# A change to a kernel

A Trainium2 kernel in Tile for eight cores. Each change is traced through the code before it is run; then its result is given, and at the end why.

## The inputs

From the reference program:

~~~python
kernel_name = 'mk_adaln_ffn_d2_seqx_r4_91ae7b'
~~~

The reference program's inputs, by name, type and shape, before any split over the cores:

~~~text
x: bfloat16 [32, 64, 1024]
cond_128: bfloat16 [32, 128]
fside_S_0: bfloat16 [64]
L0_cond_weight: bfloat16 [64, 16, 9]
L0_cond_c_weight: bfloat16 [64, 128]
L0_ffn_W: bfloat16 [1024, 1024]
L0_ffn_b: bfloat16 [1024]
L0_ffn_A: bfloat16 [64, 1024]
L0_ffn_B: bfloat16 [1024, 64]
L0_ffn_gate_w: bfloat16 [4, 1024]
L0_ffn_gate_b: bfloat16 [4]
L1_cond_W0: bfloat16 [128, 128]
L1_cond_b0: bfloat16 [128]
L1_cond_W1: bfloat16 [128, 128]
L1_cond_b1: bfloat16 [128]
L1_cond_W2: bfloat16 [128, 8]
L1_cond_b2: bfloat16 [8]
L1_cond_weight: bfloat16 [8, 64, 64, 1]
L1_cond_bias_k: bfloat16 [8, 64]
L1_ffn_W_base: bfloat16 [1024, 1024]
L1_ffn_b_base: bfloat16 [1024]
L1_ffn_W_router: bfloat16 [8, 1024]
L1_ffn_b_router: bfloat16 [8]
L1_ffn_lora_A: bfloat16 [8, 1024, 16]
L1_ffn_lora_B: bfloat16 [8, 16, 1024]
~~~

## The kernel

This version passes the check below.

~~~python
from concourse import bass, mybir
from concourse.libnrt import (
    PhysicalAddress,
    get_dma_mask_from_physical,
    logical_to_physical_core_id,
)
from concourse.masks import make_identity
BF = mybir.dt.bfloat16
F32 = mybir.dt.float32
ALU = mybir.AluOpType
AF = mybir.ActivationFunctionType
ET = mybir.EngineType
AX = mybir.AxisListType
RANKS = ("core_a", "core_b", "hbm")
GROUP = [list(range(8))]
PIECES = [(0, 0, 2), (0, 2, 4), (0, 4, 6), (0, 6, 8), (1, 0, 2), (1, 2, 4), (1, 4, 6), (1, 6, 8)]
STORES = [(0, 0), (0, 1), (1, 0), (0, 2), (1, 1), (2, 0), (1, 2), (2, 1), (3, 0), (2, 2), (4, 0), (3, 1), (3, 2), (5, 0),
          (4, 1), (4, 2), (6, 0), (5, 1), (7, 0), (6, 1), (7, 1)]
SPLIT = [[(1, 4), (4, 8)]] * 5 + [[(1, 8)]] * 3
FIRST = [sum(len(x) for x in SPLIT[:p]) for p in range(9)]
E0 = 512 + 72
E1 = 512 + 136
def input_shard_spec():
    return {
        "x": (RANKS, None, None),
        "cond_128": (RANKS, None),
        "L0_ffn_W": (RANKS, None),
        "L0_ffn_b": (RANKS,),
        "L0_ffn_A": (RANKS, None),
        "L0_ffn_gate_w": (("core_a", "core_b"), None),
        "L0_ffn_B": (RANKS, None),
        "L1_ffn_W_base": (RANKS, None),
        "L1_ffn_lora_A": (RANKS, None, None),
        "L1_ffn_W_router": (RANKS, None),
    }
def kernel(tc, ins, outs):
    nc = tc.nc
    pid = nc.sync.partition_id()
    with (
        tc.sbuf_pool(name="sb", bufs=1) as sb,
        tc.psum_pool(name="acc", bufs=4) as pacc,
        tc.psum_pool(name="cv", bufs=2) as pcv,
        tc.psum_pool(name="sm", bufs=2) as psm,
        tc.manual_schedule(engines={ET.PE, ET.SP, ET.Activation, ET.DVE, ET.Pool}),
    ):
        def T(shape, dt, name):
            return sb.tile(shape, dt, name=name)
        X = T([128, 2, 1032], BF, "X")
        edge = T([128, 8, 16], BF, "edge")
        elast = T([16, 16, 4], BF, "elast")
        XT = T([128, 2, 8, 8, 16], BF, "XT")
        XK = T([128, 2, 8, 130], BF, "XK")
        w0s = T([128, 1024], BF, "w0s")
        w1s = T([128, 1024], BF, "w1s")
        cw = T([64, 144], BF, "cw")
        cwt = T([128, 128], BF, "cwt")
        cwp = T([128, 24, 16], BF, "cwp")
        vecs = T([128, 128], BF, "vecs")
        bvec = T([128, 128], BF, "bvec")
        bk = T([128, 64], BF, "bk")
        fs = T([1, 64], BF, "fs")
        AG = T([128, 1024], BF, "AG")
        Bs = T([128, 128], BF, "Bs")
        gb = T([128, 4], BF, "gb")
        hh1 = T([128, 128], BF, "hh1")
        att = T([128, 8, 64], BF, "att")
        ums = [T([128, 128], BF, f"um{t}") for t in range(2)]
        br = T([128, 8], BF, "br")
        b2 = T([4, 8], BF, "b2")
        m0 = T([128, 128], BF, "m0")
        m1 = T([128, 128], BF, "m1")
        m2 = T([128, 8], BF, "m2")
        wk = T([128, 4, 64], BF, "wk")
        lAs = T([128, 8, 16], BF, "lAs")
        Wrs = T([128, 8], BF, "Wrs")
        lB = T([128, 1024], BF, "lB")
        wkc = T([128, 4, 64], BF, "wkc")
        bb = T([128, 1024], BF, "bb")
        mine0 = [T([128, 512], BF, "mine00"), T([128, E0], BF, "mine01")]
        mine1 = [T([128, E1], BF, "mine10"), T([128, 512], BF, "mine11")]
        mineB = T([128, 128], BF, "mineB")
        evB = T([128, 8, 128], BF, "evB")
        ev0 = [T([128, 8, 512], BF, "ev00"), T([128, 8, E0], BF, "ev01")]
        ev1 = [T([128, 8, E1], BF, "ev10"), T([128, 8, 512], BF, "ev11")]
        h0T = [T([128, 8, 128], BF, f"h0T{t}") for t in range(2)]
        h1T = [T([128, 8, 128], BF, f"h1T{t}") for t in range(2)]
        x1 = [T([128, 1024], BF, f"x1{t}") for t in range(2)]
        x1b = [T([128, 1024], F32, f"x1b{t}") for t in range(2)]
        own = [T([128, 128 * (r1 - r0)], BF, f"own{i}") for i, (t, r0, r1) in enumerate(PIECES)]
        gats = [[T([128, hi - lo, 128 * (r1 - r0)], BF, f"gat{i}{lo}") for lo, hi in SPLIT[i]] for i, (t, r0, r1) in enumerate(PIECES)]
        xv = ins["x"].rearrange("(t b) c l -> t (b c) l", b=2)
        warm = T([128, 512], BF, "warm")
        nc.vector.memset(warm[:], 0.0)
        for z in (cwp[:], edge[:], X[:, :, 0:4], AG[:], vecs[:], mineB[64:128, :], cwt[64:128, :], Bs[:, 64:128], bvec[:], gb[:], br[:], bk[:]):
            nc.vector.memset(z, 0.0)
        def row(name):
            return ins[name][:].unsqueeze(0)
        nc.sync.dma_start(out=w0s[:], in_=ins["L0_ffn_W"][:, :])
        nc.sync.dma_start(out=cw[:], in_=ins["L0_cond_weight"].rearrange("o i k -> o (i k)"))
        nc.sync.dma_start(out=X[:, 0, 4:1028], in_=xv[0, :, :])
        nc.sync.dma_start(out=X[:, 1, 4:1028], in_=xv[1, :, :])
        nc.sync.dma_start(out=elast[:], in_=ins["x"].rearrange("n (g c) l -> (n g) c l", g=4)[:, :, 1020:1024])
        nc.sync.dma_start(out=Bs[:, 0:64], in_=ins["L0_ffn_B"][:, :])
        nc.sync.dma_start(out=AG[0:8, :], in_=ins["L0_ffn_A"][:, :])
        nc.sync.dma_start(out=cwt[0:64, :], in_=ins["L0_cond_c_weight"][:, :])
        nc.sync.dma_start(out=bvec[0:1, :], in_=row("L1_cond_b0"))
        nc.sync.dma_start(out=bvec[1:2, :], in_=row("L1_cond_b1"))
        nc.sync.dma_start(out=m0[:], in_=ins["L1_cond_W0"][:, :])
        nc.sync.dma_start(out=w1s[:], in_=ins["L1_ffn_W_base"][:, :])
        nc.sync.dma_start(out=lAs[:], in_=ins["L1_ffn_lora_A"].rearrange("e (p j) r -> p (e j) r", j=8))
        nc.sync.dma_start(out=Wrs[:], in_=ins["L1_ffn_W_router"].rearrange("e (p j) -> p (e j)", j=8))
        nc.sync.dma_start(out=gb[0:1, :], in_=row("L0_ffn_gate_b"))
        nc.sync.dma_start(out=bk[::16, :], in_=ins["L1_cond_bias_k"][:, :])
        ident = T([128, 128], BF, "ident")
        make_identity(nc, ident[:])
        ones = T([128, 128], BF, "ones")
        nc.vector.memset(ones[:], 1.0)
        gsc = T([1, 8], F32, "gsc")
        nc.scalar.activation(gsc[:], ones[0:1, 0:8], AF.Gelu)
        onef = T([128, 8], F32, "onef")
        nc.vector.memset(onef[:], 1.0)
        BD = T([128, 2, 128], BF, "BD")
        uT = T([128, 2, 128], BF, "uT")
        ki = T([128, 8], F32, "ki")
        I2 = T([128, 64], BF, "I2")
        shared = [evB[:], *[e[:] for e in ev0], *[e[:] for e in ev1], *[g[:] for gg in gats for g in gg]]
        with tc.collective(replica_groups=GROUP, shared_outs=shared, sems=6 + FIRST[-1]) as cc:
            sems = cc.sems
            sent = sems[-1]
            def share(dst, src, sem):
                inc = cc.remote_dma_broadcast_einops(dst[:], src[:], remote_sem=sem, repeat="R p f -> S p R f")
                cc.wait_inc(sem, inc, acquire=[dst[:]])
            rot = [0]
            def sm(shape, dt):
                rot[0] += 1
                return psm.tile(shape, dt, name="sm") if rot[0] % 2 else pcv.tile(shape, dt, name="cv")
            def acc1(shape=(128, 512)):
                return pacc.tile(list(shape), F32, name="acc")
            wps = psm.tile([128, 512], F32, name="sm")
            nc.gpsimd.dma_start(out=vecs[0:4, :], in_=ins["cond_128"][:, :])
            nc.gpsimd.dma_start(out=AG[8:9, :], in_=ins["L0_ffn_gate_w"][:, :])
            nc.gpsimd.dma_start(out=fs[:], in_=row("fside_S_0"))
            nc.gpsimd.dma_start(out=mineB[64:65, :], in_=row("L0_ffn_b"))
            def keep_warm(n):
                for _ in range(n):
                    nc.tensor.matmul(wps[:], lhsT=warm[:, 0:128], rhs=warm[:], start=True, stop=True)
            def flip(dst, src, n):
                nc.tensor.matmul(dst, lhsT=src, rhs=ident[:, 0:n], start=True, stop=True)
            def wtrans(src, dst, i, strided, eng):
                pt = sm([128, 4, 128], BF)
                for j in range(4):
                    jj = 4 * i + j
                    nc.tensor.transpose(pt[:, j, :], src[:, jj::8] if strided else src[:, jj * 128:(jj + 1) * 128], ident[:])
                eng(out=dst[i][:, 0:512], in_=pt[:].rearrange("p j o -> p (j o)"))
            def by_position(t):
                for h, eng in ((0, nc.vector.tensor_copy), (1, nc.scalar.copy)):
                    pt = pacc.tile([128, 4, 128], BF, name="acc")
                    for k in range(4):
                        p = 4 * h + k
                        nc.tensor.transpose(pt[:, k, :], X[:, t, p:p + 1024:8], ident[:])
                    eng(out=XT[:, t, :, 4 * h:4 * h + 4, :].rearrange("i k p c -> i p k c"), in_=pt[:].rearrange("i p (k c) -> i p k c", c=16))
            def by_block(t):
                for h, eng in ((0, nc.vector.tensor_copy), (1, nc.scalar.copy)):
                    pt = sm([128, 4, 128], BF)
                    for g in range(4):
                        nc.tensor.transpose(pt[:, g, :], XT[:, t, 4 * h + g, :, :].rearrange("i p c -> i (p c)"), ident[:])
                    eng(out=XK[:, t, 4 * h:4 * h + 4, 0:128], in_=pt[:])
            def conv_mm(t, q):
                ps = acc1((128, 4, 128))
                for k in range(8):
                    b, g = divmod(k, 4)
                    for i in range(2):
                        nc.tensor.matmul(
                            ps[:, :, b * 64 + g * 16:b * 64 + g * 16 + 16],
                            lhsT=XK[:, t, k, i:i + 128],
                            rhs=TW[:, i, 4 * q:4 * q + 4, 16 * g:16 * g + 16], start=(i == 0), stop=(i == 1))
                return ps
            def conv_ev(t, q, ps):
                nc.vector.tensor_tensor(
                    out=h0T[t][:, 4 * q:4 * q + 4, :], in0=ps[:],
                    in1=ctx[:, t * 128:(t + 1) * 128].unsqueeze(1).to_broadcast([128, 4, 128]), op=ALU.add)
            def ffn0_route(t, between=None):
                ps = psm.tile([128, 8, 9], F32, name="sm")
                for j in range(8):
                    nc.tensor.matmul(ps[:], lhsT=h0T[t][:, j, :], rhs=ev0[1][:, :, 512 + 9 * j:521 + 9 * j], start=(j == 0), stop=(j == 7))
                    if j == 0:
                        nc.tensor.matmul(ps[:, 0::2, 8], lhsT=ones[:], rhs=gb[:], start=False, stop=False)
                if between:
                    between()
                sc = T([128, 4], F32, f"sc{t}")
                M = T([128, 3], F32, f"M{t}")
                um = ums[t]
                nc.scalar.copy(out=um[:, 0:8], in_=ps[:, 0, 0:8])
                nc.vector.tensor_tensor_scan(out=sc[:], data0=onef[:, 0:4], data1=ps[:, 0::2, 8], initial=-3e38,
                                             op0=ALU.mult, op1=ALU.max)
                nc.vector.tensor_scalar(out=M[:], in0=sc[:, 0:3], scalar1=sc[:, 3:4], scalar2=None, op0=ALU.is_lt)
                for k, (a, b) in enumerate(((8, 16), (16, 32), (32, 64))):
                    nc.scalar.mul(out=um[:, a:b].rearrange("p (r i) -> p r i", i=8), in_=ps[:, a // 8:b // 8, 0:8], mul=M[:, k:k + 1])
                return um
            def ffn0_main(t, lo, hi, acc, hs=(0, 1)):
                for h in hs:
                    for j in range(lo, hi):
                        nc.tensor.matmul(acc[h][:], lhsT=h0T[t][:, j, :],
                                         rhs=ev0[j // 4][:, 4 * h:4 * h + 4, (j % 4) * 128:(j % 4) * 128 + 128],
                                         start=(j == 0), stop=False)
            def ffn0_u(t, um):
                pt = psm.tile([128, 128], BF, name="sm")
                nc.tensor.transpose(pt[:], um[:], ident[:])
                nc.scalar.copy(out=uT[:, t, :], in_=pt[:])
            def ffn0_fin(t, acc, hs=(0, 1)):
                for h in hs:
                    nc.tensor.matmul(acc[h][:], lhsT=uT[0:65, t, :], rhs=evB[0:65, 4 * h:4 * h + 4, :], start=False, stop=True)
            def ffn0_out(t, acc, hs=(0, 1)):
                for h in hs:
                    sl = slice(512 * h, 512 * h + 512)
                    nc.vector.tensor_tensor(out=x1[t][:, sl], in0=acc[h][:], in1=X[:, t, 4 + 512 * h:516 + 512 * h], op=ALU.add)
            def x1_bias(t):
                for h in range(2):
                    sl = slice(512 * h, 512 * h + 512)
                    nc.gpsimd.tensor_tensor(out=x1b[t][:, sl], in0=x1[t][:, sl], in1=bb[:, sl], op=ALU.add)
            def cond1(t):
                for q in range(2):
                    ps = pcv.tile([128, 4, 128], F32, name="cv")
                    for jq in range(4):
                        j = 4 * q + jq
                        nc.tensor.matmul(ps[:, jq, :], lhsT=x1[t][:, j::8], rhs=BD[:, t, :], start=True, stop=True)
                    nc.vector.tensor_tensor(
                        out=h1T[t][:, 4 * q:4 * q + 4, :], in0=ps[:],
                        in1=agb[:, t * 128:(t + 1) * 128].unsqueeze(1).to_broadcast([128, 4, 128]), op=ALU.add)
            def ffn1_route(t):
                ps = psm.tile([128, 8, 17], F32, name="sm")
                for j in range(8):
                    nc.tensor.matmul(ps[:], lhsT=h1T[t][:, j, :], rhs=ev1[0][:, :, 512 + 17 * j:529 + 17 * j], start=(j == 0), stop=(j == 7))
                    if j == 0:
                        nc.tensor.matmul(ps[:, :, 16], lhsT=ones[:], rhs=br[:], start=False, stop=False)
                zs = T([128, 8], F32, f"zs{t}")
                cs = T([128, 8], F32, f"cs{t}")
                tk = T([128, 8], F32, f"tk{t}")
                tau = T([128, 1], F32, f"tau{t}")
                wt = T([128, 8], F32, f"wt{t}")
                hg = T([128, 128], BF, f"hg{t}")
                nc.vector.max(out=zs[:], in_=ps[:, :, 16])
                nc.vector.tensor_tensor_scan(out=cs[:], data0=onef[:], data1=zs[:], initial=-1.0, op0=ALU.mult, op1=ALU.add)
                nc.vector.tensor_tensor_reduce(out=tk[:], in0=cs[:], in1=ki[:], scale=1.0, scalar=-3e38,
                                               op0=ALU.mult, op1=ALU.max, accum_out=tau[:])
                nc.vector.tensor_scalar(out=wt[:], in0=ps[:, :, 16], scalar1=tau[:], scalar2=0.0, op0=ALU.subtract, op1=ALU.max)
                nc.vector.tensor_tensor(out=hg[:].rearrange("p (e r) -> p e r", e=8), in0=ps[:, :, 0:16],
                                        in1=wt[:].unsqueeze(2).to_broadcast([128, 8, 16]), op=ALU.mult)
                return hg
            def hg_t(t, hg):
                hgT = T([128, 128], BF, f"hgT{t}")
                pt = psm.tile([128, 128], BF, name="sm")
                nc.tensor.transpose(pt[:], hg[:], ident[:])
                nc.scalar.copy(out=hgT[:], in_=pt[:])
                return hgT
            def ffn1_mm(p, lo, hi, acc):
                t, r0, r1 = PIECES[p]
                for j in range(lo, hi):
                    nc.tensor.matmul(acc[:, 0:(r1 - r0) * 128], lhsT=h1T[t][:, j, :],
                                     rhs=ev1[j // 4][:, r0:r1, (j % 4) * 128:(j % 4) * 128 + 128],
                                     start=(j == 0), stop=False)
            def ffn1_fin(p, acc, hgT):
                t, r0, r1 = PIECES[p]
                sl = slice(128 * r0, 128 * r1)
                n = (r1 - r0) * 128
                nc.tensor.matmul(acc[:, 0:n], lhsT=hgT[:], rhs=lB[:, sl], start=False, stop=True)
                nc.vector.tensor_tensor(out=own[p][:], in0=acc[:, 0:n], in1=x1b[t][:, sl], op=ALU.add)
                gather(p)
            def gather(p):
                for arm in tc.SwitchCoreId([ET.Pool]):
                    me = arm.logical % 8
                    phys = [logical_to_physical_core_id(arm.logical - me + r, arm.node_id_4, trn_type="TRN2") for r in range(8)]
                    masks = [get_dma_mask_from_physical(c, phys[0]) for c in phys]
                    pa = PhysicalAddress.from_phys(phys[0])
                    for i, (lo, hi) in enumerate(SPLIT[p]):
                        sem = sems[5 + FIRST[p] + i]
                        if lo <= me < hi:
                            cc.remote_dma(gats[p][i][:, me - lo, :], own[p][:], remote_sem=sem, pid=pa.pnc, routing_id=pa.rid,
                                          dma_engine_mask=masks[me], local_sem=sent)
                            if p == len(PIECES) - 1:
                                cc.wait_inc(sent, len(PIECES) * masks[me].bit_count(), acquire_for_writing=[o[:] for o in own],
                                            block_collective=True)
                        elif me == 0:
                            cc.wait_inc(sem, sum(m.bit_count() for m in masks[lo:hi]), acquire=[gats[p][i][:]])
            def load_last(h):
                sl = slice(512 * h, 512 * h + 512)
                nc.gpsimd.dma_start(out=bb[:, sl], in_=row("L1_ffn_b_base")[:, sl].to_broadcast([128, 512]))
                nc.gpsimd.dma_start(out=lB[:, sl], in_=ins["L1_ffn_lora_B"].rearrange("e r o -> (e r) o")[:, sl])
            keep_warm(5)
            TW = T([128, 2, 8, 64], BF, "TW")
            def bands(i):
                pt = sm([128, 8, 64], F32)
                for q in range(8):
                    flip(pt[:, q, :], cwp[:, 7 + 8 * i - q:15 + 8 * i - q, :].rearrange("o p c -> o (p c)"), 64)
                nc.scalar.copy(out=TW[:, i, :, :], in_=pt[:])
            nc.vector.tensor_copy(out=cwp[0:64, 7:16, :], in_=cw[:].rearrange("o (i k) -> o k i", k=9))
            wtrans(w0s, mine0, 0, True, nc.vector.tensor_copy)
            share(ev0[0], mine0[0], sems[0])
            bands(0)
            bands(1)
            nc.gpsimd.dma_start(out=m1[:], in_=ins["L1_cond_W1"][:, :])
            nc.gpsimd.dma_start(out=m2[:], in_=ins["L1_cond_W2"][:, :])
            nc.gpsimd.dma_start(out=b2[:], in_=row("L1_cond_b2").to_broadcast([4, 8]))
            for z in (hh1, att):
                nc.gpsimd.memset(z[:], 0.0)
            for um in ums:
                nc.gpsimd.memset(um[:, 64:128], 0.0)
                nc.gpsimd.memset(um[:, 64:65], 1.0)
            by_position(0)
            nc.vector.tensor_copy(out=edge[0:16, 0:4, :], in_=elast[:].rearrange("r c p -> r p c"))
            by_position(1)
            cwT = T([128, 64], BF, "cwT")
            cT = T([128, 4], BF, "cT")
            pt = sm([128, 512], F32)
            flip(pt[:, 128:256], Bs[:], 128)
            flip(pt[:, 16:80], cwt[:], 64)
            flip(pt[:, 80:84], vecs[:], 4)
            flip(pt[:, 0:16], edge[:].rearrange("r p c -> r (p c)"), 16)
            pa = acc1((128, 8, 9))
            for j in range(4):
                flip(pa[:, j, :], AG[:, j::8], 9)
            nc.vector.tensor_copy(out=cwT[:], in_=pt[:, 16:80])
            nc.vector.tensor_copy(out=cT[:], in_=pt[:, 80:84])
            nc.vector.tensor_copy(out=XK[:, :, :, 128], in_=pt[:, 0:16].rearrange("p (t k) -> p t k", t=2))
            nc.scalar.copy(out=mineB[0:64, :], in_=pt[0:64, 128:256])
            by_block(0)
            for j in range(4, 8):
                flip(pa[:, j, :], AG[:, j::8], 9)
            cp = T([128, 4, 64], BF, "cp")
            nc.vector.tensor_tensor(out=cp[:], in0=cwT[:].unsqueeze(1).to_broadcast([128, 4, 64]),
                                    in1=cT[:].unsqueeze(2).to_broadcast([128, 4, 64]), op=ALU.mult)
            nc.vector.tensor_tensor(out=cp[0:1, :, :], in0=cp[0:1, :, :], in1=fs[:].unsqueeze(1).to_broadcast([1, 4, 64]), op=ALU.add)
            by_block(1)
            pw = pacc.tile([128, 4, 128], BF, name="acc")
            for j in range(4):
                nc.tensor.transpose(pw[:, j, :], w0s[:, j + 4::8], ident[:])
            c00 = conv_mm(0, 0)
            ctx = T([128, 256], F32, "ctx")
            pc = sm([128, 4, 64], F32)
            nc.tensor.matmul(pc[:], lhsT=ones[:], rhs=cp[:], start=True, stop=True)
            nc.vector.tensor_copy(out=ctx[:], in_=pc[:].rearrange("p n o -> p (n o)"))
            nc.scalar.copy(out=mine0[1][:, 0:512], in_=pw[:].rearrange("p j o -> p (j o)"))
            nc.scalar.copy(out=mine0[1][:, 512:584], in_=pa[:].rearrange("p j r -> p (j r)"))
            share(ev0[1], mine0[1], sems[1])
            share(evB, mineB, sems[4])
            nc.gpsimd.dma_start(out=wk[:], in_=ins["L1_cond_weight"].rearrange("(j a) o i u -> (a o) j (i u)", a=2))
            nc.gpsimd.dma_start(out=br[0:1, :], in_=row("L1_ffn_b_router"))
            c01 = conv_mm(0, 1)
            conv_ev(0, 0, c00)
            conv_ev(0, 1, c01)
            c10 = conv_mm(1, 0)
            conv_ev(1, 0, c10)
            ml = mine1[0][:, 512:648].rearrange("p (j f) -> p j f", f=17)
            nc.gpsimd.tensor_copy(out=ml[:, :, 0:16], in_=lAs[:])
            nc.gpsimd.tensor_copy(out=ml[:, :, 16], in_=Wrs[:])
            c11 = conv_mm(1, 1)
            conv_ev(1, 1, c11)
            pt = sm([128, 2], F32)
            flip(pt[:], bvec[:], 2)
            bT = T([128, 2], F32, "bT")
            nc.scalar.copy(out=bT[:], in_=pt[:])
            ph = sm([128, 4], F32)
            nc.tensor.matmul(ph[:], lhsT=m0[:], rhs=cT[:], start=True, stop=True)
            hh0 = T([128, 4], BF, "hh0")
            nc.scalar.activation(hh0[:], ph[:], AF.Gelu, bias=bT[:, 0:1])
            a0 = [acc1(), acc1()]
            ffn0_main(0, 0, 1, a0, (0,))
            wtrans(w1s, mine1, 0, True, nc.scalar.copy)
            share(ev1[0], mine1[0], sems[2])
            ffn0_main(0, 0, 1, a0, (1,))
            wtrans(w1s, mine1, 1, True, nc.vector.tensor_copy)
            nc.vector.tensor_tensor(out=I2[:], in0=ident[:, 0:64], in1=ident[:, 64:128], op=ALU.add)
            ph = sm([128, 4], F32)
            nc.tensor.matmul(ph[:], lhsT=m1[:], rhs=hh0[:], start=True, stop=True)
            nc.scalar.activation(hh1[:, 0:4], ph[:], AF.Gelu, bias=bT[:, 1:2])
            load_last(0)
            nc.gpsimd.memset(BD[:], 0.0)
            for k in range(8):
                nc.gpsimd.memset(ki[:, k:k + 1], 1.0 / (k + 1))
            nc.gpsimd.tensor_copy(out=wkc[:], in_=wk[:])
            share(ev1[1], mine1[1], sems[3])
            load_last(1)
            ffn0_main(0, 1, 3, a0)
            pl = sm([128, 8], F32)
            nc.tensor.matmul(pl[:], lhsT=hh1[:], rhs=m2[:], start=True, stop=True)
            lg = T([4, 8], F32, "lg")
            nc.vector.tensor_tensor(out=lg[:], in0=pl[0:4, :], in1=b2[:], op=ALU.add)
            nmx = T([4, 1], F32, "nmx")
            nc.vector.tensor_reduce(out=nmx[:], in_=lg[:], axis=AX.X, op=ALU.max, negate=True)
            ex = T([4, 8], F32, "ex")
            sm_ = T([4, 1], F32, "sm_")
            nc.scalar.activation(ex[:], lg[:], AF.Exp, bias=nmx[:], accum_out=sm_[:])
            rc = T([4, 1], F32, "rc")
            nc.vector.reciprocal(out=rc[:], in_=sm_[:])
            nc.vector.tensor_scalar(out=att[0:4, :, :], in0=ex[:].unsqueeze(2).to_broadcast([4, 8, 64]), scalar1=rc[:], scalar2=None, op0=ALU.mult)
            ffn0_main(0, 3, 4, a0)
            a1 = [acc1(), acc1()]
            ffn0_main(1, 0, 2, a1)
            attP = T([128, 16], BF, "attP")
            attT = T([128, 4], BF, "attT")
            def att_transposed():
                pa = sm([128, 20], F32)
                for j in range(4):
                    nc.tensor.matmul(pa[:, 4 * j:4 * j + 4], lhsT=att[:, 2 * j:2 * j + 2, :].rearrange("n a o -> n (a o)"),
                                     rhs=ident[:, 0:4], start=True, stop=True)
                nc.tensor.matmul(pa[:, 16:20], lhsT=att[:].rearrange("n k o -> n (k o)")[:, ::4], rhs=ident[:, 0:4], start=True, stop=True)
                nc.scalar.copy(out=attP[:], in_=pa[:, 0:16])
                nc.scalar.copy(out=attT[:], in_=pa[:, 16:20])
            um0 = ffn0_route(0, att_transposed)
            D = T([128, 4, 4, 64], BF, "D")
            nc.vector.tensor_tensor(out=D[:], in0=wkc[:].unsqueeze(2).to_broadcast([128, 4, 4, 64]),
                                    in1=attP[:].rearrange("p (j n) -> p j n", n=4).unsqueeze(3).to_broadcast([128, 4, 4, 64]), op=ALU.mult)
            bp = T([128, 4, 64], BF, "bp")
            nc.vector.tensor_tensor(out=bp[:], in0=bk[:].unsqueeze(1).to_broadcast([128, 4, 64]),
                                    in1=attT[:].unsqueeze(2).to_broadcast([128, 4, 64]), op=ALU.mult)
            ffn0_main(0, 4, 7, a0)
            ffn0_u(0, um0)
            ffn0_main(0, 7, 8, a0)
            ffn0_fin(0, a0, (0,))
            ffn0_out(0, a0, (0,))
            pg = sm([128, 2, 64], F32)
            for t in range(2):
                for j in range(4):
                    nc.tensor.matmul(pg[:, t, :], lhsT=D[:, j, 2 * t:2 * t + 2, :].rearrange("p b i -> p (b i)"),
                                     rhs=I2[:], start=(j == 0), stop=(j == 3))
            nc.scalar.copy(out=BD[0:64, :, 0:64], in_=pg[0:64, :, :])
            nc.scalar.copy(out=BD[64:128, :, 64:128], in_=pg[64:128, :, :])
            ffn0_fin(0, a0, (1,))
            ffn0_out(0, a0, (1,))
            pb = sm([128, 256], F32)
            nc.tensor.matmul(pb[:], lhsT=ones[:], rhs=bp[:], start=True, stop=True)
            agb = T([128, 256], F32, "agb")
            nc.scalar.copy(out=agb[:], in_=pb[:])
            um1 = ffn0_route(1)
            ffn0_main(1, 2, 3, a1)
            cond1(0)
            x1_bias(0)
            ffn0_main(1, 3, 5, a1)
            hg0 = ffn1_route(0)
            ffn0_main(1, 5, 7, a1)
            ffn0_u(1, um1)
            b0 = acc1()
            ffn1_mm(0, 0, 4, b0)
            hgT0 = hg_t(0, hg0)
            ffn0_main(1, 7, 8, a1, (0,))
            ffn0_fin(1, a1, (0,))
            ffn0_out(1, a1, (0,))
            ffn1_mm(0, 4, 8, b0)
            ffn1_fin(0, b0, hgT0)
            ffn0_main(1, 7, 8, a1, (1,))
            ffn0_fin(1, a1, (1,))
            ffn0_out(1, a1, (1,))
            x1_bias(1)
            b1 = acc1()
            ffn1_mm(1, 0, 8, b1)
            ffn1_fin(1, b1, hgT0)
            cond1(1)
            b2_ = acc1()
            ffn1_mm(2, 0, 8, b2_)
            ffn1_fin(2, b2_, hgT0)
            hg1 = ffn1_route(1)
            b2_ = acc1()
            ffn1_mm(3, 0, 8, b2_)
            ffn1_fin(3, b2_, hgT0)
            b3 = acc1()
            ffn1_mm(4, 0, 4, b3)
            hgT1 = hg_t(1, hg1)
            ffn1_mm(4, 4, 8, b3)
            ffn1_fin(4, b3, hgT1)
            for p in (5, 6, 7):
                b = acc1()
                ffn1_mm(p, 0, 8, b)
                ffn1_fin(p, b, hgT1)
            ov = outs[0].rearrange("(R t b) c l -> t (b c) R l", R=8, t=2)
            with tc.If(pid == 0):
                for p, k in STORES:
                    t, r0, r1 = PIECES[p]
                    lo, hi = (0, 1) if k == 0 else SPLIT[p][k - 1]
                    src = own[p][:].unsqueeze(1) if k == 0 else gats[p][k - 1][:]
                    nc.sync.dma_start(out=ov[t, :, lo:hi, 128 * r0:128 * r1], in_=src)
~~~

## The check

Each version is built for the chip and then run in the instruction-level simulator with its race detector on. The run must end, and the outputs must be finite and agree with the reference within bounds. A version can fail by a data race, a semaphore race, a deadlock, NaN or inf, wrong values, a read of memory that it has not written, or a refusal by the build. The simulator fills memory that was never written with NaN and refuses most reads of bytes that still belong to an earlier tile. Tile gives a tile its slot at its first write; tiles of one tag take their slots in the order in which the code first writes them, while other ready work may be reordered; a deadlock over slots is found when the kernel is built.

## Change 1, to the kernel above

~~~diff
--- before.py
+++ after.py
@@ -128,7 +128,7 @@
             sems = cc.sems
             sent = sems[-1]
             def share(dst, src, sem):
-                inc = cc.remote_dma_broadcast_einops(dst[:], src[:], remote_sem=sem, repeat="R p f -> S p R f")
+                inc = cc.remote_dma_broadcast_einops(dst[:], src[:], remote_sem=sem, local_sem=sent, repeat="R p f -> S p R f")
                 cc.wait_inc(sem, inc, acquire=[dst[:]])
             rot = [0]
             def sm(shape, dt):
@@ -278,10 +278,11 @@
                             cc.remote_dma(gats[p][i][:, me - lo, :], own[p][:], remote_sem=sem, pid=pa.pnc, routing_id=pa.rid,
                                           dma_engine_mask=masks[me], local_sem=sent)
                             if p == len(PIECES) - 1:
-                                cc.wait_inc(sent, len(PIECES) * masks[me].bit_count(), acquire_for_writing=[o[:] for o in own],
-                                            block_collective=True)
-                        elif me == 0:
-                            cc.wait_inc(sem, sum(m.bit_count() for m in masks[lo:hi]), acquire=[gats[p][i][:]])
+                                cc.wait_inc(sent, len(PIECES) * masks[me].bit_count(), acquire_for_writing=[o[:] for o in own])
+                    if me == 0 and p == len(PIECES) - 1:
+                        for q in range(len(PIECES)):
+                            for i, (lo, hi) in enumerate(SPLIT[q]):
+                                cc.wait_inc(sems[5 + FIRST[q] + i], sum(m.bit_count() for m in masks[lo:hi]), acquire=[gats[q][i][:]], block_collective=True)
             def load_last(h):
                 sl = slice(512 * h, 512 * h + 512)
                 nc.gpsimd.dma_start(out=bb[:, sl], in_=row("L1_ffn_b_base")[:, sl].to_broadcast([128, 512]))
@@ -471,6 +472,9 @@
                 b = acc1()
                 ffn1_mm(p, 0, 8, b)
                 ffn1_fin(p, b, hgT1)
+            cc.wait_inc(sent, 5 * nc.gpsimd.remote_dma_broadcast_local_sem_inc, block_collective=True,
+                        acquire_for_writing=[mineB[:], *[m[:] for m in mine0], *[m[:] for m in mine1]])
+            cc.settled(sems[5:])
             ov = outs[0].rearrange("(R t b) c l -> t (b c) R l", R=8, t=2)
             with tc.If(pid == 0):
                 for p, k in STORES:
~~~

### Trace

1. Hunks in diff order.
 - Hunk 1: `share` passes `local_sem=sent`, so each broadcast gains a second semaphore, `sent = sems[-1]`. The remote semaphore and `wait_inc(sem, inc, acquire=[dst[:]])` stay.
 - Hunk 2: in `gather`, the senders' wait on `sent` in the last piece loses `block_collective=True`. The per-piece wait in the arm `me == 0` goes. A new block in that arm, at `p == len(PIECES) - 1`, waits on all gather semaphores, each with `block_collective=True`.
 - Hunk 3: after the last `ffn1_fin`, every core waits `cc.wait_inc(sent, 5 * nc.gpsimd.remote_dma_broadcast_local_sem_inc, ...)` with `acquire_for_writing` on the five broadcast sources, then calls `cc.settled(sems[5:])`.
 - No tile, shape, pool tag or PSUM bank changes.

2. Semaphore indices. `SPLIT` has five entries of two ranges and three of one, so `FIRST` = 0, 2, 4, 6, 8, 10, 11, 12, 13. `sems=6 + FIRST[-1]` gives 19 semaphores, 0 to 18. Broadcasts use 0 to 4. Gathers use 5 + 0 = 5 up to 5 + 12 = 17. `sent` is 18. Does a gather index collide with `sent`? For p = 7, i = 0 it is 5 + 12 = 17, so no. `sems[5:]` covers 5 to 18 and so includes `sent`. This index check closes.

3. Hunk 2, the moved waits of core 0. Are `me`, `masks` and `gats` in scope where they are used? The new `if me == 0 and p == len(PIECES) - 1` is indented at the level of `for i, (lo, hi) in enumerate(SPLIT[p])`, inside `for arm in tc.SwitchCoreId([ET.Pool])`. So `masks` belongs to that arm. The inner loop rebinds `i`, `lo` and `hi` only after the earlier loop has ended.
 - q = 0: sems[5] for cores 1 to 3, acquiring `gats[0][0]`; sems[6] for cores 4 to 7, acquiring `gats[0][1]`.
 - q = 4: sems[13] and sems[14].
 - q = 7: sems[17] for cores 1 to 7, acquiring `gats[7][0]`.
 That is 13 waits, the same set as before, with the same sums `sum(m.bit_count() for m in masks[lo:hi])`.

4. Can the deferred waits hang core 0? Its Pool work between gathers 0 and 7 includes `x1_bias(1)`, which no longer sits behind a wait. The senders post pieces from their own `own[p]` and need nothing from core 0 after the broadcasts. Core 0 sends nothing, since every `lo` is at least 1. All 13 semaphores reach their sums independently of core 0's Pool.

5. Does any store read `gats` before its acquire? The stores follow in code under `with tc.If(pid == 0)`, after gather 7. Each stored `gats[p][k-1]` is named in one of the 13 acquires. For (0, 1) it is `gats[0][0]`, acquired on sems[5]; for (7, 1) it is `gats[7][0]`, acquired on sems[17]. Stores with k = 0 read core 0's `own[p]`, written by VectorE. The data path closes through these acquires.

6. Hunk 1, who increments `sent`? `share` is called for `ev0[0]`, `ev0[1]`, `evB`, `ev1[0]` and `ev1[1]`: five broadcasts on every core. Each now raises local `sent` by what the last hunk names `remote_dma_broadcast_local_sem_inc`; call it L. The count 5 in the new wait matches five calls. Core 0's total is 5L.

7. Cores 1 to 7 also raise `sent` from the gather. For core 3, `1 <= 3 < 4` selects i = 0 in pieces 0 to 4, and `1 <= 3 < 8` selects it in pieces 5 to 7: eight sends. For core 7, i = 1 in pieces 0 to 4 and i = 0 in 5 to 7: again eight. With b = `masks[me].bit_count()`, the gather adds 8b. The total on `sent` is 5L + 8b.

8. Which waits consume that total? On a sender the first in code is, in `gather(7)`, `cc.wait_inc(sent, len(PIECES) * masks[me].bit_count(), acquire_for_writing=[o[:] for o in own])`: 8b. The second is the new wait for 5L more. Together they match the total, so if the waits accumulate, the second has one meaning: everything has finished. The sum raises no hang.

9. Does the first wait have one meaning? Its amount is 8b, intended as the eight sends out of `own`. Up to 5L of broadcast increments go to the same semaphore, and no earlier wait consumes them. When Pool reaches gather 7, `sent` may hold all 5L plus part of the gather's increments. The wait then passes while up to min(5L, 8b) of the gather's increments are still missing. In another schedule the eight gather sends fill it while a broadcast's local increment is late. Different increments can meet the wait.

10. Could something order the broadcasts' local increments ahead, so that the waited value is fixed? `cc.wait_inc(sem, inc, acquire=[dst[:]])` in `share` waits on the remote semaphore, `sems[0]` to `sems[4]`, not on `sent`. It shows arrival of data at this core, not completion of this core's own sends to the seven others. Even with all 5L already posted, a threshold of 8b is not 5L + 8b. Only if the builder's count already included the broadcasts would it differ, and the code passes 8b alone before the 5L wait.

11. Does queue order rescue it? The Trainium skill's page on DMA says DMAs through one engine are not ordered in completion, and that two DMAs in flight sharing a semaphore let a threshold be filled by the later one's early engine completions. It advises one semaphore per in-flight slot. Here thirteen transfers share `sent`, with a partial threshold between. Nothing printed orders their increments.

12. Is there memory damage too? The early wait acquires `own` for writing, but no later line writes `own`. The last wait acquires `mine0`, `mine1` and `mineB`, and nothing writes them afterwards either. So the outputs stay right and no data race follows; the fault lies in the semaphore itself.

13. The last hunk's `cc.settled(sems[5:])` has no printed definition. It comes after both waits and cannot change which increments meet the earlier one. Whether its argument is accepted cannot be read here. The wait's `acquire_for_writing` names whole SBUF tiles, as the passing wait does for `own`.

14. Weighing. The moved core-0 waits keep matching counts and come before the stores, and the total on `sent` balances. The fault met first is the 8b wait on cores 1 to 7, which the newly added, unconsumed 5L increments can satisfy instead of the intended sends. That holds on every schedule, as a property of the shared semaphore. The forecast is a semaphore race, with an unseen rule of `settled` as the lesser risk.

Verdict before the run: it fails with a semaphore race (chance of passing: 20 in 100).

### Result

The version failed with a semaphore race.

~~~text
concourse.bass_interp.WorkerRaceCondition: Worker process crashed during simulation: 5 (exit code 1), 7 (exit code 1), 8 (exit code 1)
Worker 5 raised bass_rust.SemaphoreRace: Pool (I-6213) waits for semaphore $119 collective_18_88 >= 64, which can be met by Pool (I-247) (incremented it to 16), Pool (I-378) (incremented it to 32), Pool (I-380) (incremented it to 48), Pool (I-458) (incremented it to 64) and also by Pool (I-660) (incremented it to 88), Pool (I-1125) (incremented it to 96), Pool (I-1597) (incremented it to 104), Pool (I-2078) (incremented it to 112), Pool (I-2542) (incremented it to 120), Pool (I-3002) (incremented it to 128), Pool (I-3462) (incremented it to 136), Pool (I-3924) (incremented it to 144): on hardw [cut]
(The other workers' errors are in this exception's `raised`, and on stderr.)
~~~

## Trying a fix

Step 9 found it: `sent` (`collective_18_88`) is awaited at 64, eight sends of 8, but four broadcasts of 16 reach 64 too. The cut message runs to 144 = 80 + 64. Broadcasts need their own semaphore, and the sends their own blocking wait before `settled`.

~~~diff
--- before.py
+++ after.py
@@ -125,9 +125,9 @@
         I2 = T([128, 64], BF, "I2")
         shared = [evB[:], *[e[:] for e in ev0], *[e[:] for e in ev1], *[g[:] for gg in gats for g in gg]]
-        with tc.collective(replica_groups=GROUP, shared_outs=shared, sems=6 + FIRST[-1]) as cc:
+        with tc.collective(replica_groups=GROUP, shared_outs=shared, sems=7 + FIRST[-1]) as cc:
             sems = cc.sems
             sent = sems[-1]
             def share(dst, src, sem):
-                inc = cc.remote_dma_broadcast_einops(dst[:], src[:], remote_sem=sem, local_sem=sent, repeat="R p f -> S p R f")
+                inc = cc.remote_dma_broadcast_einops(dst[:], src[:], remote_sem=sem, local_sem=sems[-2], repeat="R p f -> S p R f")
                 cc.wait_inc(sem, inc, acquire=[dst[:]])
             rot = [0]
@@ -279,5 +279,6 @@
                                           dma_engine_mask=masks[me], local_sem=sent)
                             if p == len(PIECES) - 1:
-                                cc.wait_inc(sent, len(PIECES) * masks[me].bit_count(), acquire_for_writing=[o[:] for o in own])
+                                cc.wait_inc(sent, len(PIECES) * masks[me].bit_count(), acquire_for_writing=[o[:] for o in own],
+                                            block_collective=True)
                     if me == 0 and p == len(PIECES) - 1:
                         for q in range(len(PIECES)):
@@ -473,5 +474,5 @@
                 ffn1_mm(p, 0, 8, b)
                 ffn1_fin(p, b, hgT1)
-            cc.wait_inc(sent, 5 * nc.gpsimd.remote_dma_broadcast_local_sem_inc, block_collective=True,
+            cc.wait_inc(sems[-2], 5 * nc.gpsimd.remote_dma_broadcast_local_sem_inc, block_collective=True,
                         acquire_for_writing=[mineB[:], *[m[:] for m in mine0], *[m[:] for m in mine1]])
             cc.settled(sems[5:])
~~~

With 20 semaphores, gathers keep 5 to 17, broadcasts take 18 and `sent` becomes 19. The 64 then counts all eight sends and nothing else, and the 80 counts all five broadcasts, so no other increment can meet either wait. Both are blocking before `settled(sems[5:])`. Risks are one semaphore too many, or a rule of `settled` about the arm of core 0, whose missing count the join pads. Both seem smaller than the cured fault. Chance of passing: 80 in 100.

The patched version passed the check.

The run confirms that the two-semaphore form passes; the patched version was not run on a chip. It cures the fault: neither count can now be met by the other's increments. It gives up counting both kinds of transfer on `sent` and takes back one removal of `block_collective=True`, whose need was not tested alone. "Broadcasts need their own semaphore" is too strong: the 80 wait, blocking ahead of the first gather, would also order the sends; that was not run.

## Why change 1 failed

A wait must not be met by different sets of increments that nothing orders, and the detector enforces this. Before the change the gather sends were the only transfers that raised `sent`, so the senders' count was its whole total at their wait. What makes Pool wait for the smaller count is not printed.

No printed line rewrites `own` or the broadcast sources after the waits. On a chip nothing printed is harmed; only the checker objects.

The trace in hindsight. Step 9 decided it; steps 6 to 8 supplied the counts, and step 11's 13 transfers is right. Step 4 is false where it says `x1_bias(1)` "no longer sits behind a wait": the removed waits of core 0 lacked `block_collective=True`, so they executed nothing and held no engine. Step 9's 8b wait had lost `block_collective=True`, so the call itself executes nothing, but the message shows Pool waiting for its count, with the same two ways of being met. Step 10's doubt, whether the count already included the broadcasts, is settled by the `>= 64` in the message. Step 13 left `cc.settled` open; the patched version keeps that line and passes, so it is accepted there.

To carry over. When a change adds increments from new transfers to a semaphore that already has a wait, recount every wait on it: a threshold below the full total of what can have been sent by then can be met by the wrong increments, unless each increment that it does not count is ordered after the wait or after the increments that it counts.
